# A change to a kernel

A Trainium2 kernel in raw Bass. Each change is traced through the code before it is run; then its result is given, and at the end why.

## The inputs

From the reference program:

~~~python
kernel_name = 'mk_vit_tower_d1_tok_img768_r4_a41bc5'
~~~

The reference program's inputs, by name, type and shape:

~~~text
x: float32 [16, 3, 96, 96]
L0_tok_conv_w: float32 [192, 3, 16, 16]
L0_tok_conv_b: float32 [192]
L0_tok_pos_table: float32 [1024, 192]
L0_attn_w_in: float32 [576, 192]
L0_attn_w_out: float32 [192, 192]
L0_ffn_Wg: float32 [128, 192]
L0_ffn_e_bias: float32 [128]
L0_ffn_W_gate_up: float32 [128, 192, 928]
L0_ffn_W_down: float32 [128, 464, 192]
L0_ffn_Wsg: float32 [192, 928]
L0_ffn_Wsu: float32 [192, 928]
L0_ffn_Wsd: float32 [928, 192]
~~~

## The kernel

This version passes the check below. Parts that the changes do not touch are left out, as marked.

~~~python
from contextlib import ExitStack
import numpy as np
import concourse.bass as bass
from concourse import mybir
F32 = mybir.dt.float32
BF16 = mybir.dt.bfloat16
I32 = mybir.dt.int32
U32 = mybir.dt.uint32
ALU = mybir.AluOpType
ACT = mybir.ActivationFunctionType
AX = mybir.AxisListType
RMAX = bass.bass_isa.ReduceOp.max
IMAGES, CHANNELS, SIDE, PATCH = 16, 3, 96, 16
GRID = SIDE // PATCH
SEQ = GRID * GRID
TOKENS = IMAGES * SEQ
PIXELS = CHANNELS * PATCH * PATCH
PIX_CHUNKS = PIXELS // 128
D = 192
HALF = D // 2
TABLE_SIDE = 32
BUSY_LOAD, BUSY_NORM, BUSY_BATCH, BUSY_NORM2, BUSY_ITEMS = 6, 16, 10, 18, 3
TT = 96
NT = TOKENS // TT
HEADS, HD = 12, 16
HEADS_HALF = HEADS // 2
PAIRS = IMAGES // 2
DVE_PAIRS, POOL_PAIRS = 2, 3
BN_BY_DVE = 3
SLOT = 64
ROW = HEADS * SEQ
REP = 3
GROUPS = HEADS // REP
E, TOPK, CAP, INNER = 128, 6, 192, 464
WIDE = 2 * INNER
DOWN_FULL = 3
DOWN_REST = INNER - DOWN_FULL * 128
KEPT_MAX = TOKENS * TOPK
XROWS = KEPT_MAX + TT
XCOLS = D + 2
ITEMS_MAX = E + KEPT_MAX // (TT + 1)
PASSES_MAX = ITEMS_MAX // 2 + 1
STEPS, LAG = 2 * NT, 2
RANKS_STEP, TABLES_STEP = 2, 4
POOL_STEPS, POOL_AMID, DVE_FROM_TILE = 6, 2, 3
TABLE = ITEMS_MAX + 7
RING = 4
NOWHERE = 65536.0
TAKEN = -1e30
ROUTE_SCALE = 2.5
MAGIC = 12582912.0
QMAX = 127.0
TINY = 1e-8
EPS = 1e-5
C_IDENT = 0
C_BEFORE = 128
C_ONES = 256
C_POS = 384
C_COUNT = C_POS + TOKENS
C_HEADK = C_COUNT + TABLE
C_HEADV = C_HEADK + HEADS_HALF * SEQ
C_INDEX = C_HEADV + REP * SEQ
C_END = C_INDEX + 3
def constants():
    c = np.zeros((128, C_END), np.float32)
    c[:, C_IDENT:C_IDENT + 128] = np.eye(128)
    c[:, C_BEFORE:C_BEFORE + 128] = np.triu(np.ones((128, 128)), 1)
    c[:, C_ONES:C_ONES + 128] = 1
    for t in range(TOKENS):
        down, across = t % SEQ // GRID, t % GRID
        quarter = 2 * (down // (GRID // 2)) + across // (GRID // 2)
        c[SEQ // 4 * quarter + down % (GRID // 2) * (GRID // 2) + across % (GRID // 2), C_POS + t] = 1
    c[SEQ, C_POS:C_POS + TOKENS] = 1
    c[:, C_COUNT:C_COUNT + TABLE] = np.arange(TABLE)
    for p in range(HALF):
        h = p // HD
        c[p, C_HEADK + h * SEQ:C_HEADK + (h + 1) * SEQ] = 1
        c[p, C_HEADV + h % REP * SEQ:C_HEADV + (h % REP + 1) * SEQ] = 1
    c[:, C_INDEX] = np.arange(128)
    c[:, C_INDEX + 2] = np.arange(128) + TOKENS
    return c
def table_steps():
    edges = np.arange(1.0 / TABLE_SIDE, 1.0, 1.0 / TABLE_SIDE, dtype=np.float32)
    at = np.arange(0.0, 1.0 - 1e-6, 1.0 / GRID, dtype=np.float32)
    return [int(v) for v in np.searchsorted(edges, at, side="right")]
def vit_tower(nc, patches, conv_w, conv_b, pos_table, w_in, w_out, w_gate, e_bias,
              w_gate_up, w_down, ws_gate, ws_up, ws_down, consts, out):
    steps = table_steps()
    x_rows = nc.dram_tensor("x_rows", [XROWS, XCOLS], F32).ap()
    sums = [nc.dram_tensor(name, [TOKENS + TT, D], F32).ap() for name in ("sums_even", "sums_odd")]
    with ExitStack() as ctx:
        def sem(name):
            return ctx.enter_context(nc.semaphore(name))
        def keep(name, shape, dt=F32):
            return ctx.enter_context(nc.sbuf_tensor(name, shape, dt))
        cst = keep("cst", [128, C_END])
        ident = cst[:, C_IDENT:C_IDENT + 128]
        before = cst[:, C_BEFORE:C_BEFORE + 128]
        ones = cst[:, C_ONES:C_ONES + 128]
        count = cst[:, C_COUNT:C_COUNT + TABLE]
        ident_b = keep("ident_b", [128, 128], BF16)
        before_b = keep("before_b", [128, 128], BF16)
        ones_b = keep("ones_b", [128, 128], BF16)
        h = keep("h", [TT, NT, D])
        wg = keep("wg", [HALF, 2, E])
        bias = keep("bias", [TT, E])
        sh_gu = keep("sh_gu", [HALF, 2, 2, WIDE])
        sh_d = keep("sh_d", [128, 2, DOWN_FULL + 1, D])
        stat = keep("stat", [TT, NT, 6])
        mv = keep("mv", [TT, NT, 2])
        nrm = keep("nrm", [TT, 4, NT])
        zrow = keep("zrow", [TT, XCOLS])
        am = keep("am", [128, 12])
        gm = keep("gm", [128, 12])
        sc = keep("sc", [128, 40])
        magic = keep("magic", [128, 1])
        minus_magic = keep("minus_magic", [128, 1])
        spare = keep("spare", [1, 1])
        idle = keep("idle", [128, 512], BF16)
        ps = ctx.enter_context(nc.psum_tensor("ps", [128, 8, 512], F32))
        def bank_b(i, n):
            return ps[:, i, 0:n // 2].bitcast(BF16)
        with ExitStack() as part:
            def attn(name, shape, dt=F32):
                return part.enter_context(nc.sbuf_tensor(name, shape, dt))
            xp = attn("xp", [128, NT, PIX_CHUNKS, TT])
            cw = attn("cw", [128, PIX_CHUNKS, D])
            pos = attn("pos", [SEQ + 1, D])
            z = attn("z", [TT, NT, D])
            zT = attn("zT", [HALF, 2, TOKENS])
            wi = attn("wi", [HALF, 2, 3 * D])
            wi_q = attn("wi_q", [HALF, 2, 3 * D])
            wo = attn("wo", [HALF, 2, D])
            wo_q = attn("wo_q", [HALF, 2, D], BF16)
            qkv = attn("qkv", [HALF, 6, TOKENS])
            qk = qkv[:, 0:4, :]
            v_q = attn("v_q", [HALF, 2, TOKENS], BF16)
            v_rep = attn("v_rep", [HALF, 2, IMAGES, REP * SEQ], BF16)
            q_q = attn("q_q", [HALF, 2, IMAGES, SLOT], BF16)
            k_q = attn("k_q", [HALF, 2, TOKENS], BF16)
            k_blk = attn("k_blk", [HALF, 2, IMAGES, HEADS_HALF * SEQ], BF16)
            sums_in = attn("sums_in", [TT, 2, NT, D])
            v_blk = attn("v_blk", [REP * SEQ, IMAGES, D], BF16)
            s = attn("s", [128, PAIRS, ROW])
            row = attn("row", [128, 4, PAIRS * HEADS])
            a_q = attn("a_q", [128, PAIRS, ROW], BF16)
            aT = attn("aT", [REP * SEQ, PAIRS, GROUPS, 2, SLOT], BF16)
            headk_b = attn("headk_b", [HALF, HEADS_HALF * SEQ], BF16)
            headv_b = attn("headv_b", [HALF, REP * SEQ], BF16)
            c_t = attn("c_t", [128, PAIRS, D])
            c_q = attn("c_q", [128, PAIRS, D], BF16)
            cT = attn("cT", [HALF, 2, TOKENS], BF16)
            zq = qk[:, 0:2, :].rearrange("p a (b c) -> p (a b) c", c=D)
            y_t = qk[:, 2:4, :].rearrange("p a (b c) -> p (a b) c", c=D)
            r = sums_in[:, 0, :, :]
            cen = sums_in[:, 1, :, :]
            sq = s[0:TT, 0:3, 0:2 * D].rearrange("p a (b c) -> p a b c", b=2)
            bn = s[0:TT, 4, 0:2 * D].rearrange("p (a c) -> p a c", a=2)
            bn2 = s[0:TT, 5, 0:2 * D].rearrange("p (a c) -> p a c", a=2)
            peak = s[0:TT, 6, 0:2 * D].rearrange("p (a c) -> p a c", a=2)
        def moe(name, shape, dt=F32):
            return ctx.enter_context(nc.sbuf_tensor(name, shape, dt))
        z2 = moe("z2", [TT, NT, D])
        z2T = moe("z2T", [HALF, 2, TOKENS])
        sig = moe("sig", [TT, NT, E])
        choice = moe("choice", [TT, NT, E])
        top = moe("top", [TT, NT, 8])
        topi = moe("topi", [TT, NT, 8], U32)
        topf = moe("topf", [TT, NT, 8])
        mask = moe("mask", [TT, NT, E], BF16)
        place = moe("place", [TT, NT, E])
        base_row = moe("base_row", [TT, E])
        late = moe("late", [TT, NT, E])
        pick = moe("pick", [TT, 2, TOPK, E])
        weight = moe("weight", [TT, NT, TOPK])
        dest = moe("dest", [TT, NT, TOPK])
        dest_i = moe("dest_i", [TT, NT, TOPK], I32)
        wsum = moe("wsum", [TT, 3, NT])
        pairs = moe("pairs", [TT, NT, TOPK, XCOLS])
        ecol = moe("ecol", [128, 16])
        ecol_b = moe("ecol_b", [128, 4], BF16)
        kept_b = moe("kept_b", [128, TT], BF16)
        lim_col = moe("lim_col", [128, 2, TT])
        oh = moe("oh", [128, 4, TABLE])
        tab = moe("tab", [1, 6, TABLE], I32)
        past = moe("past", [1, TABLE])
        limit = moe("limit", [TT, TABLE + 1])
        r_gu = moe("r_gu", [HALF, RING, 2 * WIDE])
        r_d = moe("r_d", [128, RING, (DOWN_FULL + 1) * D])
        xt = moe("xt", [TT, 2, XCOLS])
        xT = moe("xT", [HALF, 2, TT])
        silu_g = moe("silu_g", [TT, INNER])
# ... lines 193 to 206 left out
        def col(i, p=128):
            return sc[0:p, i:i + 1]
# ... lines 209 to 230 left out
        r_ready, mean_done, cen_ready, sq_ready, sq_done = sem("r_ready"), sem("mean_done"), sem("cen_ready"), sem("sq_ready"), sem("sq_done")
# ... lines 232 to 241 left out
        def both(name):
            return [sem(name + "_even"), sem(name + "_odd")]
# ... lines 244 to 253 left out
        dve_chain = sem("dve_chain")
        def half_rows(dram, a):
            rows = TOKENS // 2
            return dram[a * rows:(a + 1) * rows, :].rearrange("(t p) d -> p t d", p=TT)
        def half_tiles(a):
            return slice(a * NT // 2, (a + 1) * NT // 2)
        def shared_turned(n):
            return (4, innerT) if n == STEPS - 1 else (2, sh_iT)
        def product_ready(n):
            return (sh_in_ready[0], n + 1) if n < POOL_STEPS else (sh_in_ready[1], n - POOL_STEPS + 1)
# ... lines 264 to 267 left out
        def load_positions(engine, a):
            run = step * (quarter_side - 1) + 1
            table = pos_table.rearrange("(a r b c) d -> a b r c d", a=2, r=half_side, b=2)
            for b in range(2):
                first = quarter_side ** 2 * (2 * a + b)
                engine.dma_start(pos[first:first + quarter_side ** 2, :], table[a, b, 0:run:step, 0:run:step, :]).then_inc(ld_pos[a], 16)
        @block.sync
        def _(sp):
            sp.dma_start(cw[:], conv_w).then_inc(ld_conv, 16)
            for t in range(NT):
                sp.dma_start(xp[:, t, :, :], patches[:, t, :, :]).then_inc(ld_pix[t], 16)
            sp.dma_start(wi[:], w_in).then_inc(ld_wi, 16)
            sp.dma_start(wo[:], w_out).then_inc(ld_wo, 16)
            sp.dma_start(cst[:, 0:C_POS], consts[:, 0:C_POS]).then_inc(ld_const, 16)
            sp.dma_start(cst[:, C_COUNT:C_END], consts[:, C_COUNT:C_END]).then_inc(ld_const, 16)
            for i in range(2):
                part = slice(i * INNER, (i + 1) * INNER)
                sp.dma_start(sh_gu[:, i, :, 0:INNER], ws_gate[:, part].rearrange("(c p) n -> p c n", p=HALF)).then_inc(ld_shared, 16)
                sp.dma_start(sh_gu[:, i, :, INNER:WIDE], ws_up[:, part].rearrange("(c p) n -> p c n", p=HALF)).then_inc(ld_shared, 16)
                full = ws_down[i * INNER:i * INNER + DOWN_FULL * 128, :]
                sp.dma_start(sh_d[:, i, 0:DOWN_FULL, :], full.rearrange("(c p) n -> p c n", p=128)).then_inc(ld_shared, 16)
                sp.dma_start(sh_d[0:DOWN_REST, i, DOWN_FULL, :], ws_down[i * INNER + DOWN_FULL * 128:(i + 1) * INNER, :]).then_inc(ld_shared, 16)
            sp.wait_ge(tables_ready, 1)
            sp.wait_ge(rows_zeroed, 16)
            expert_pairs = sp.value_load(tab[0:1, 4, 1:2], min_val=1, max_val=E // 2)
            def load_expert(order, j):
                expert = sp.value_load(tab[0:1, 2, bass.ds(order, 1)], min_val=0, max_val=E - 1)
                free_at = sp.value_load(tab[0:1, 3, bass.ds(order, 1)], min_val=1, max_val=ITEMS_MAX + 2)
                sp.wait_ge(yy_done, free_at)
                sp.nop()
                slot = (order + 1) % RING
                sp.dma_start(r_gu[:, bass.ds(slot, 1), :].rearrange("p a (c n) -> p (a c) n", c=2),
                             w_gate_up[bass.ds(expert, 1)].rearrange("a (c p) n -> p (a c) n", p=HALF)).then_inc(gu_loaded[j], 16)
                sp.dma_start(r_d[:, bass.ds(slot, 1), 0:DOWN_FULL * D].rearrange("p a (c n) -> p (a c) n", n=D),
                             w_down[bass.ds(expert, 1), 0:DOWN_FULL * 128, :].rearrange("a (c p) n -> p (a c) n", p=128)).then_inc(d_loaded[j], 16)
                sp.dma_start(r_d[0:DOWN_REST, bass.ds(slot, 1), DOWN_FULL * D:(DOWN_FULL + 1) * D].rearrange("p a n -> p (a n)"),
                             w_down[bass.ds(expert, 1), DOWN_FULL * 128:INNER, :].rearrange("a p n -> p (a n)")).then_inc(rest_loaded[j], 16)
            def expert_landed(j, loads):
                for part in (d_loaded, rest_loaded, gu_loaded):
                    sp.wait_ge(part[j], 16 * loads)
                sp.sem_inc(weights_ready, 1)
            load_expert(0, 0)
            with sp.Fori(0, expert_pairs) as i:
                load_expert(2 * i + 1, 1)
                expert_landed(0, i + 1)
                load_expert(2 * i + 2, 0)
                expert_landed(1, i + 1)
            expert_landed(0, expert_pairs + 1)
            passes = sp.value_load(tab[0:1, 4, 2:3], min_val=1, max_val=PASSES_MAX)
            evens = sp.value_load(tab[0:1, 4, 3:4], min_val=1, max_val=ITEMS_MAX // 2 + 1)
            for j in range(2):
                sp.wait_ge(y_added[j], 16 * (evens, passes)[j] + 16)
                sp.nop()
                for a in range(2):
                    sp.dma_start(last[:, j, half_tiles(a), :], half_rows(sums[j], a)).then_inc(last_loaded[a][j], 16)
            sp.wait_ge(last_added, 1)
            sp.dma_start(half_rows(out, 0), last[:, 0, half_tiles(0), :]).then_inc(stored[0], 16)
            sp.wait_ge(x_loaded[1], 16 * passes + 16)
            sp.wait_ge(y_added[0], 16 * passes + 16)
            sp.sem_inc(all_landed, 1)
            for a in range(2):
                sp.wait_ge(stored[a], 16)
# ... lines 330 to 340 left out
            def all_max(first, width=1):
                n[0] += 1
                pool.wait_ge(amax, n[0])
                pool.partition_all_reduce(gm[:, first:first + width], am[:, first:first + width], 128, RMAX).then_inc(gmax, 1)
# ... lines 345 to 371 left out
            def shared_product(n):
                pool.wait_ge(sh_silu, n + 1)
                pool.wait_ge(sh_u_ready, n + 1)
                if n >= LAG:
                    pool.wait_ge(sh_T_done, n - LAG + 1)
                pool.tensor_tensor(sh_i[:, n % LAG, :], sh_g[:, n % LAG, :], sh_u[:, n % LAG, :], ALU.mult).then_inc(sh_in_ready[0], 1)
            for n in range(POOL_STEPS - POOL_AMID):
                shared_product(n)
            pool.wait_ge(rows_zeroed, 16)
            pool.wait_ge(zcopy_ready, TOPK)
            for i in range(NT):
                pool.wait_ge(pairs_ready, i + 1)
                for k in range(TOPK):
                    pool.indirect_dma_start(x_rows[:, :], bass.IndirectOffsetOnAxis(dest_i[:, i, k:k + 1], 0),
                                            pairs[:, i, k, :], None, bounds_check=XROWS - 1, oob_is_err=False).then_inc(scattered, 16)
                    if i < POOL_AMID and k == 2:
                        shared_product(POOL_STEPS - POOL_AMID + i)
            pool.wait_ge(tables_ready, 1)
            pool.wait_ge(sums_stored, 16)
            passes = pool.value_load(tab[0:1, 4, 2:3], min_val=1, max_val=PASSES_MAX)
            last_row = pool.to_reg(TOKENS + TT - 1)
            with pool.Fori(0, passes) as i:
                now = pool.snap(i + 1)
                soon = pool.snap(i + 2)
                for j in range(2):
                    q = 1 - j
                    pool.wait_ge(y_added[q], 16 * now)
                    pool.wait_ge(y_ready[q], (now, soon)[j])
                    pool.sem_inc(y_taken, 1)
                    pool.indirect_dma_start(sums[q][:, :], bass.IndirectOffsetOnAxis(goal[:, q:q + 1], 0), yrow[:, q, :], None,
                                            bounds_check=last_row, compute_op=ALU.add).then_inc(y_added[q], 16)
        @block.scalar
        def _(act):
            act.dma_start(cst[0:SEQ + 1, C_POS:C_COUNT], consts[0:SEQ + 1, C_POS:C_COUNT]).then_inc(ld_pos[0], 16)
            load_positions(act, 0)
            act.dma_start(wg[:], w_gate).then_inc(ld_wg, 16)
            act.dma_start(bias[:], e_bias.partition_broadcast(TT)).then_inc(ld_wg, 16)
            act.wait_ge(zeroed, 6)
            act.wait_ge(scaled, 1)
            act.activation(wi_q[:], wi[:], ACT.Identity, bias=magic[0:HALF, :], scale=col(WI_I, HALF)).then_inc(wi_shift, 1)
            act.wait_ge(scaled, 2)
            act.activation(wo[:], wo[:], ACT.Identity, bias=magic[0:HALF, :], scale=col(WO_I, HALF)).then_inc(wo_shift, 1)
            for i in range(3):
                act.wait_ge(conv_done, i + 1)
                act.activation(h[:, 2 * i:2 * i + 2, :], ps[0:TT, i, 0:2 * D].rearrange("p (a c) -> p a c", a=2), ACT.Copy).then_inc(h_ready, 1)
            act.wait_ge(var_ready, 1)
            act.activation(nrm[:, 1, :], nrm[:, 0, :], ACT.Sqrt).then_inc(std_ready, 1)
            for g in range(4):
                half, kc = g // 2, g % 2
                act.wait_ge(zT_done, g + 1)
                act.activation(zT[:, kc, half * 288:(half + 1) * 288], ps[0:HALF, 3 + g, 0:288], ACT.Copy).then_inc(zT_ready, 1)
            def out_of_psum(g):
                m, half = g // 2, g % 2
                act.wait_ge(proj_done, g + 1)
                act.activation(qkv[:, m, half * 288:(half + 1) * 288], ps[0:HALF, g % 8, 0:288], ACT.Copy).then_inc(proj_copied, 1)
            for g in range(8):
                out_of_psum(g)
            act.wait_ge(scaled, 4)
            for c in range(2):
                for first, inverse in ((2, K_I), (0, Q_I)):
                    act.activation(qkv[:, first + c, :], qkv[:, first + c, :], ACT.Identity, bias=magic[0:HALF, :], scale=col(inverse, HALF)).then_inc(qk_shift, 1)
                if c == 0:
                    for g in range(8, 12):
                        out_of_psum(g)
            for p in range(PAIRS):
                act.wait_ge(s_done, p + 1)
                act.activation(s[:, p, :], ps[:, p, 0:ROW], ACT.Copy).then_inc(s_copied, 1)
            act.wait_ge(v_scaled, 1)
            act.activation(qkv[:, 4:6, :], qkv[:, 4:6, :], ACT.Identity, bias=magic[0:HALF, :], scale=col(V_I, HALF)).then_inc(v_shift, 1)
            act.wait_ge(v_shift, 1)
            for kc in range(2):
                act.activation(v_q[:, kc, :], qkv[:, 4 + kc, :], ACT.Identity, bias=minus_magic[0:HALF, :]).then_inc(v_rounded, 1)
            act.activation(spare[:], zrow[0:1, 0:1], ACT.Exp)
            act.wait_ge(scaled, 5)
            for p in range(DVE_PAIRS, PAIRS):
                act.activation(s[:, p, :], s[:, p, :], ACT.Identity, bias=magic[:, :], scale=col(S_I)).then_inc(s_shift, 1)
            for p in range(PAIRS):
                act.wait_ge(s_diff, p + 1)
                act.activation(s[:, p, :], s[:, p, :], ACT.Exp, scale=col(S_S)).then_inc(e_done, 1)
            for i in range(4):
                act.wait_ge(v_turned, i + 1)
                act.activation(v_blk[:, 4 * i:4 * i + 4, :], bank_b(4 + i, 4 * D)[0:REP * SEQ, :].rearrange("p (b c) -> p b c", b=4), ACT.Copy).then_inc(vblk_ready, 1)
            for p in range(PAIRS):
                act.wait_ge(aT_done, p + 1)
                act.activation(aT[:, p, :, :, 0:SEQ],
                               bank_b(p % 4, 512)[0:REP * SEQ, :].rearrange("p (g i q) -> p g i q", g=GROUPS, i=2)[:, :, :, 0:SEQ],
                               ACT.Copy).then_inc(aT_ready, 1)
            act.wait_ge(scaled, 3)
            act.activation(zq, z[:, :, :], ACT.Identity, bias=magic[0:TT, :], scale=col(Z_I, TT)).then_inc(z_shift, 1)
            act.wait_ge(scaled, 7)
            for p in range(0, PAIRS, 2):
                act.activation(c_t[:, p:p + 2, :], ps[:, 4 + p // 2, 0:2 * D].rearrange("p (a c) -> p a c", a=2),
                               ACT.Identity, bias=magic[:, :], scale=col(C_I)).then_inc(c_shift, 1)
            for p in range(PAIRS):
                act.wait_ge(cT_done, p + 1)
                act.activation(cT[:, :, 2 * p * SEQ:2 * (p + 1) * SEQ].rearrange("p c (i q) -> p c i q", i=2),
                               bank_b(p % 4, 256)[0:HALF, :].rearrange("p (c i q) -> p c i q", c=2, i=2)[:, :, :, 0:SEQ],
                               ACT.Copy).then_inc(cT_ready, 1)
            act.wait_ge(scaled, 8)
            for i in range(3):
                act.activation(y_t[:, 2 * i:2 * i + 2, :], ps[0:TT, 4 + i, 0:2 * D].rearrange("p (a c) -> p a c", a=2),
                               ACT.Identity, bias=magic[0:TT, :], scale=col(Y_I, TT)).then_inc(y_shift, 1)
            act.activation(spare[:], zrow[0:1, 0:1], ACT.Sqrt)
            for i in range(3):
                act.wait_ge(cen_ready, i + 1)
                act.activation(sq[:, i, :, :], cen[:, 2 * i:2 * i + 2, :], ACT.Square).then_inc(sq_ready, 1)
            act.wait_ge(var_ready, 2)
            act.activation(bn[:, 1, :], bn[:, 0, :], ACT.Sqrt).then_inc(std_ready, 1)
            act.wait_ge(scaled, 9)
            later = slice(BN_BY_DVE, NT)
            act.activation(cen[:, later, :], cen[:, later, :], ACT.Identity, bias=magic[0:TT, :], scale=col(R_I, TT)).then_inc(bn_rounded, 1)
            act.wait_ge(bn_rounded, 1)
            act.activation(cen[:, later, :], cen[:, later, :], ACT.Identity, bias=minus_magic[0:TT, :]).then_inc(bn_rounded, 1)
            act.wait_ge(var_ready, 3)
            act.activation(nrm[:, 1, :], nrm[:, 0, :], ACT.Sqrt).then_inc(std_ready, 1)
            for g in range(4):
                half, kc = g // 2, g % 2
                act.wait_ge(z2T_done, g + 1)
                act.activation(z2T[:, kc, half * 288:(half + 1) * 288], ps[0:HALF, g, 0:288], ACT.Copy).then_inc(z2T_ready, 1)
            for i in range(2):
                n = 4 if i == 0 else 2
                act.wait_ge(logits_done, i + 1)
                act.activation(sig[:, 4 * i:4 * i + n, :], ps[0:TT, 4 + i, 0:n * E].rearrange("p (a c) -> p a c", a=n), ACT.Sigmoid).then_inc(sig_ready, 1)
            for n in range(STEPS + LAG):
                m = n - LAG
                if n == STEPS - 1:
                    act.wait_ge(tables_ready, 1)
                    passes = act.value_load(tab[0:1, 4, 2:3], min_val=1, max_val=PASSES_MAX)
                    second_row = act.value_load(tab[0:1, 1, 1:2], min_val=0, max_val=KEPT_MAX)
                if n < STEPS:
                    act.wait_ge(sh_gu_done, 2 * n + 1)
                    if m >= 0:
                        act.wait_ge(*product_ready(m))
                    act.activation(sh_g[:, n % LAG, :], ps[0:TT, 0, 0:INNER], ACT.Silu).then_inc(sh_silu, 1)
                if m >= 0:
                    act.wait_ge(sh_T_done, m + 1)
                    bank, rows_T = shared_turned(m)
                    if 1 <= m < STEPS - 1:
                        act.wait_ge(sh_y_done, m)
                    act.activation(rows_T[:, 0:DOWN_FULL, :], ps[:, bank, 0:DOWN_FULL * TT].rearrange("p (a c) -> p a c", c=TT), ACT.Copy).then_inc(sh_T_ready, 1)
                    act.activation(rows_T[0:DOWN_REST, DOWN_FULL, :], ps[0:DOWN_REST, bank, DOWN_FULL * TT:(DOWN_FULL + 1) * TT], ACT.Copy).then_inc(sh_T_ready, 1)
                if n < STEPS:
                    act.wait_ge(sh_gu_done, 2 * n + 2)
                    act.activation(sh_u[:, n % LAG, :], ps[0:TT, 1, 0:INNER], ACT.Copy).then_inc(sh_u_ready, 1)
                if n < TOPK // 2:
                    for k in (2 * n, 2 * n + 1):
                        act.activation(pairs[:, :, k, 0:D], z2[:, :, :], ACT.Copy).then_inc(zcopy_ready, 1)
                if n == STEPS + LAG - 1:
                    act.wait_ge(scattered, 16 * NT * TOPK)
                    act.dma_start(xt[:, 0, :], x_rows[0:TT, :]).then_inc(first_x, 16)
                if m >= 0 and m % 2:
                    act.wait_ge(sh_y_done, m + 1)
                    act.activation(sh_y[:, m // 2, :], ps[0:TT, 3, 0:D], ACT.Copy).then_inc(sh_y_ready, 1)
            act.dma_start(xt[:, 1, :], x_rows[bass.ds(second_row, TT), :]).then_inc(x_loaded[1], 16)
            act.wait_ge(first_xT, 1)
            act.activation(xT[:, :, :], ps[0:HALF, 4, 0:2 * TT].rearrange("p (a c) -> p a c", a=2), ACT.Copy).then_inc(xT_ready[0], 1)
            act.sem_inc(silu_ready[1], 1)
            act.wait_ge(sums_ready, 1)
            act.dma_start(sums[0][0:TOKENS, :].rearrange("(t p) d -> p t d", p=TT), sh_y[:, :, :]).then_inc(sums_stored, 16)
            with act.Fori(0, passes) as i:
                now = act.snap(i + 1)
                for j in range(2):
                    next_row = act.value_load(tab[0:1, 1, bass.ds(2 * i + (j + 2), 1)], min_val=0, max_val=KEPT_MAX)
                    act.wait_ge(g_done[j], now)
                    act.wait_ge(inner_ready[1 - j], now)
                    act.activation(silu_g[:], ps[0:TT, 0, 0:INNER], ACT.Silu).then_inc(silu_ready[j], 1)
                    act.wait_ge(noted[j], now)
                    act.nop()
                    act.dma_start(xt[:, j, :], x_rows[bass.ds(next_row, TT), :]).then_inc(x_loaded[j], 16)
                    act.wait_ge(xT_done[1 - j], now)
                    act.activation(xT[:, :, :], ps[0:HALF, 4, 0:2 * TT].rearrange("p (a c) -> p a c", a=2), ACT.Copy).then_inc(xT_ready[1 - j], 1)
            act.wait_ge(last_added, 2)
            act.dma_start(half_rows(out, 1), last[:, 0, half_tiles(1), :]).then_inc(stored[1], 16)
        @block.tensor
        def _(pe):
            def keep_busy(times):
                for _ in range(times):
                    pe.matmul(ps[:, 7, :], idle[:, 0:128], idle[:, :], start=True, stop=True)
            pe.wait_ge(idle_ready, 1)
            keep_busy(BUSY_LOAD)
            pe.sem_inc(yy_done, 1)
            pe.wait_ge(ld_conv, 16)
            for t in range(NT):
                pe.wait_ge(ld_pix[t], 16)
                dst = ps[0:TT, t // 2, (t % 2) * D:(t % 2 + 1) * D]
                for c in range(PIX_CHUNKS):
                    pe.matmul(dst, xp[:, t, c, :], cw[:, c, :], start=(c == 0), stop=False)
                if t == 0:
                    pe.wait_ge(ld_pos[0], 16 * 3)
                    pe.wait_ge(ld_pos[1], 16 * 3)
                mm = pe.matmul(dst, cst[0:SEQ + 1, C_POS + t * TT:C_POS + (t + 1) * TT], pos[:, :], start=False, stop=True)
                if t % 2:
                    mm.then_inc(conv_done, 1)
            def turned(src, first_bank, ready, done):
                for g in range(4):
                    half, kc = g // 2, g % 2
                    pe.wait_ge(ready, 3 * half + 3)
                    for j in range(3):
                        mm = pe.transpose(ps[0:HALF, first_bank + g, j * TT:(j + 1) * TT],
                                          src[:, 3 * half + j, kc * HALF:(kc + 1) * HALF], ident[0:TT, 0:TT])
                    mm.then_inc(done, 1)
            pe.wait_ge(ld_const, 32)
            keep_busy(BUSY_NORM)
            turned(z, 3, z_ready, zT_done)
            pe.wait_ge(wi_ready, 1)
            pe.wait_ge(zT_ready, 4)
            for g in range(12):
                m, half = g // 2, g % 2
                if g >= 8:
                    pe.wait_ge(proj_copied, g - 7)
                for kc in range(2):
                    mm = pe.matmul(ps[0:HALF, g % 8, 0:288], wi_q[:, kc, m * HALF:(m + 1) * HALF],
                                   zT[:, kc, half * 288:(half + 1) * 288], start=(kc == 0), stop=(kc == 1))
                mm.then_inc(proj_done, 1)
            pe.wait_ge(proj_copied, 12)
            for c in range(2):
                pe.wait_ge(q_ready, c + 1)
                pe.wait_ge(kblk_ready, c + 1)
                for p in range(PAIRS):
                    for b in range(2):
                        mm = pe.matmul(ps[b * SLOT:(b + 1) * SLOT, p, c * 216:(c + 1) * 216],
                                       q_q[:, c, 2 * p + b, :], k_blk[:, c, 2 * p + b, :], start=True, stop=True)
                    if c == 1:
                        mm.then_inc(s_done, 1)
            pe.wait_ge(s_copied, PAIRS)
            pe.wait_ge(consts_b, 4)
            for img in range(IMAGES):
                for kc in range(2):
                    pe.wait_ge(vrep_ready, 2)
                    at = img % 4 * D + kc * HALF
                    mm = pe.transpose(bank_b(4 + img // 4, 4 * D)[0:REP * SEQ, at:at + HALF], v_rep[:, kc, img, :], ident_b[0:HALF, 0:HALF])
                if img % 4 == 3:
                    mm.then_inc(v_turned, 1)
            pe.wait_ge(vblk_ready, 4)
            for p in range(PAIRS + 1):
                if p < PAIRS:
                    pe.wait_ge(a_ready, p + 1)
                    if p >= 4:
                        pe.wait_ge(aT_ready, p - 3)
                    for g in range(GROUPS):
                        mm = pe.transpose(bank_b(p % 4, 512)[0:REP * SEQ, g * 128:(g + 1) * 128],
                                          a_q[:, p, g * REP * SEQ:(g + 1) * REP * SEQ], ident_b[:, :])
                    mm.then_inc(aT_done, 1)
                if p >= 1:
                    q = p - 1
                    pe.wait_ge(aT_ready, q + 1)
                    for b in range(2):
                        for g in range(GROUPS):
                            at = (q % 2) * D + g * REP * HD
                            mm = pe.matmul(ps[b * SLOT:(b + 1) * SLOT, 4 + q // 2, at:at + REP * HD],
                                           aT[:, q, g, b, :], v_blk[:, 2 * q + b, g * REP * HD:(g + 1) * REP * HD],
                                           start=True, stop=True)
                    mm.then_inc(c_done, 1)
            pe.wait_ge(aT_ready, PAIRS)
            for p in range(PAIRS):
                pe.wait_ge(c_ready, p // 2 + 1)
                if p >= 4:
                    pe.wait_ge(cT_ready, p - 3)
                for kc in range(2):
                    mm = pe.transpose(bank_b(p % 4, 256)[0:HALF, kc * 128:(kc + 1) * 128],
                                      c_q[:, p, kc * HALF:(kc + 1) * HALF], ident_b[:, :])
                mm.then_inc(cT_done, 1)
            pe.wait_ge(cT_ready, PAIRS)
            pe.wait_ge(wo_ready, 1)
            for t in range(NT):
                for kc in range(2):
                    mm = pe.matmul(ps[0:TT, 4 + t // 2, (t % 2) * D:(t % 2 + 1) * D], cT[:, kc, t * TT:(t + 1) * TT],
                                   wo_q[:, kc, :], start=(kc == 0), stop=(kc == 1))
                if t % 2:
                    mm.then_inc(y_done, 1)
            keep_busy(BUSY_BATCH)
            for t in range(NT):
                pe.wait_ge(r_ready, t // 2 + 1)
                mm = pe.matmul(ps[0:TT, 7, 0:D], ones[0:TT, 0:TT], r[:, t, :], start=(t == 0), stop=(t == NT - 1))
            mm.then_inc(mean_done, 1)
            for t in range(NT):
                pe.wait_ge(sq_ready, t // 2 + 1)
                mm = pe.matmul(ps[0:TT, 6, 0:D], ones[0:TT, 0:TT], sq[:, t // 2, t % 2, :], start=(t == 0), stop=(t == NT - 1))
            mm.then_inc(sq_done, 1)
            pe.wait_ge(scaled, 9)
            keep_busy(BUSY_NORM2)
            turned(z2, 0, z2_ready, z2T_done)
            pe.wait_ge(z2T_ready, 4)
            pe.wait_ge(ld_wg, 32)
            for t in range(NT):
                for kc in range(2):
                    mm = pe.matmul(ps[0:TT, 4 + t // 4, (t % 4) * E:(t % 4 + 1) * E], z2T[:, kc, t * TT:(t + 1) * TT],
                                   wg[:, kc, :], start=(kc == 0), stop=(kc == 1))
                if t in (3, NT - 1):
                    mm.then_inc(logits_done, 1)
            def shared_gate_up(n, up):
                t, half = n // 2, n % 2
                if n >= 1:
                    pe.wait_ge((sh_silu, sh_u_ready)[up], n)
                for kc in range(2):
                    mm = pe.matmul(ps[0:TT, up, 0:INNER], z2T[:, kc, t * TT:(t + 1) * TT],
                                   sh_gu[:, half, kc, up * INNER:(up + 1) * INNER], start=(kc == 0), stop=(kc == 1))
                mm.then_inc(sh_gu_done, 1)
            def shared_turn(n):
                pe.wait_ge(*product_ready(n))
                bank = shared_turned(n)[0]
                for c in range(DOWN_FULL + 1):
                    rows = 128 if c < DOWN_FULL else DOWN_REST
                    mm = pe.transpose(ps[0:rows, bank, c * TT:(c + 1) * TT], sh_i[:, n % LAG, c * 128:c * 128 + rows], ident[0:TT, 0:TT])
                mm.then_inc(sh_T_done, 1)
            def shared_down(n):
                t, half = n // 2, n % 2
                pe.wait_ge(sh_T_ready, 2 * n + 2)
                if half == 0 and t >= 1:
                    pe.wait_ge(sh_y_ready, t)
                for c in range(DOWN_FULL + 1):
                    rows = 128 if c < DOWN_FULL else DOWN_REST
                    mm = pe.matmul(ps[0:TT, 3, 0:D], shared_turned(n)[1][0:rows, c, :], sh_d[0:rows, half, c, :],
                                   start=(half == 0 and c == 0), stop=(half == 1 and c == DOWN_FULL))
                mm.then_inc(sh_y_done, 1)
            def ranks():
                for t in range(NT):
                    pe.wait_ge(mask_ready, t + 1)
                    for j in range(t):
                        pe.matmul(ps[0:TT, 6 + t // 4, (t % 4) * E:(t % 4 + 1) * E], ones_b[0:TT, 0:TT], mask[:, j, :], start=(j == 0), stop=False)
                    pe.matmul(ps[0:TT, 6 + t // 4, (t % 4) * E:(t % 4 + 1) * E], before_b[0:TT, 0:TT], mask[:, t, :], start=(t == 0), stop=True)
                pe.wait_ge(sig_ready, 2)
                for t in range(NT):
                    mm = pe.matmul(ps[:, 5, 0:1], mask[:, t, :], ones_b[0:TT, 0:1], start=(t == 0), stop=(t == NT - 1))
                mm.then_inc(rank_done, 1)
            def bases():
                pe.wait_ge(kept_ready, 1)
                pe.matmul(ps[0:TT, 5, 128:256], kept_b[:, :], before_b[:, :], start=True, stop=True)
                pe.matmul(ps[:, 5, 256:260], before_b[:, :], ecol_b[:, :], start=True, stop=True).then_inc(base_done, 1)
            def tables():
                pe.wait_ge(hot_ready, 1)
                for dst, value in ((ps[0:1, 4, 0:TABLE], 0), (ps[0:1, 5, 0:TABLE], 1)):
                    for second in range(2):
                        pe.matmul(dst, ecol[:, 8 + 4 * second + value:9 + 4 * second + value], oh[:, second, :],
                                  start=(second == 0), stop=(second == 1))
                pe.matmul(ps[0:1, 5, 256:256 + TABLE], ecol[:, 10:11], oh[:, 2, :], start=True, stop=True)
                pe.matmul(ps[0:1, 4, 256:256 + TABLE], ecol[:, 11:12], oh[:, 3, :], start=True, stop=True)
                pe.matmul(ps[0:1, 6, 0:2], ones[:, 0:1], ecol[:, 4:6], start=True, stop=True)
                pe.matmul(ps[0:TT, 7, 0:TABLE], lim_col[:, 0, :], oh[:, 0, :], start=True, stop=False)
                pe.matmul(ps[0:TT, 7, 0:TABLE], lim_col[:, 1, :], oh[:, 1, :], start=False, stop=True).then_inc(table_done, 1)
            pe.wait_ge(ld_shared, 16 * 8)
            for n in range(STEPS + LAG):
                if n < STEPS:
                    shared_gate_up(n, 0)
                if n == RANKS_STEP + 1:
                    bases()
                if LAG <= n < STEPS + LAG - 1:
                    shared_turn(n - LAG)
                if n < STEPS:
                    shared_gate_up(n, 1)
                if n == STEPS + LAG - 2:
                    pe.wait_ge(tables_ready, 1)
                    shared_turn(STEPS - 1)
                if n >= LAG:
                    shared_down(n - LAG)
                if n == RANKS_STEP:
                    ranks()
                if n == TABLES_STEP:
                    tables()
            def turn_x(j, done):
                for kc in range(2):
                    mm = pe.transpose(ps[0:HALF, 4, kc * TT:(kc + 1) * TT], xt[:, j, kc * HALF:(kc + 1) * HALF], ident[0:TT, 0:TT])
                mm.then_inc(done, 1)
            pe.wait_ge(tables_ready, 1)
            passes = pe.value_load(tab[0:1, 4, 2:3], min_val=1, max_val=PASSES_MAX)
            pe.wait_ge(first_x, 16)
            turn_x(0, first_xT)
            pe.wait_ge(sh_T_ready, 2 * STEPS)
            pe.wait_ge(sh_y_ready, NT)
            pe.wait_ge(bank_zeroed, 1)
            keep_busy(BUSY_ITEMS)
            with pe.Fori(0, passes) as i:
                now = pe.snap(i + 1)
                x_now = pe.snap(16 * now)
                order = [None, None]
                for j in range(2):
                    q = 1 - j
                    order[j] = pe.value_load(tab[0:1, 0, bass.ds(2 * i + j, 1)], min_val=0, max_val=E)
                    gu = r_gu[:, bass.ds(order[j] % RING, 1), :].rearrange("p a n -> p (a n)")
                    pe.wait_ge(weights_ready, order[j])
                    pe.wait_ge(xT_ready[j], now)
                    pe.wait_ge(silu_ready[q], now)
                    for kc in range(2):
                        mm = pe.matmul(ps[0:TT, 0, 0:INNER], xT[:, kc, :], gu[:, kc * WIDE:kc * WIDE + INNER], start=(kc == 0), stop=(kc == 1))
                    mm.then_inc(g_done[j], 1)
                    pe.wait_ge(inner_ready[q], now)
                    for c in range(DOWN_FULL):
                        pe.transpose(ps[:, 2, c * TT:(c + 1) * TT], inner[:, c * 128:(c + 1) * 128], ident[0:TT, 0:TT])
                    pe.transpose(ps[0:DOWN_REST, 2, DOWN_FULL * TT:(DOWN_FULL + 1) * TT], inner[:, DOWN_FULL * 128:INNER],
                                 ident[0:TT, 0:TT]).then_inc(iT_done[q], 1)
                    for kc in range(2):
                        mm = pe.matmul(ps[0:TT, 1, 0:INNER], xT[:, kc, :], gu[:, kc * WIDE + INNER:(kc + 1) * WIDE], start=(kc == 0), stop=(kc == 1))
                    mm.then_inc(u_done[j], 1)
                    pe.wait_ge(x_loaded[q], x_now)
                    turn_x(q, xT_done[q])
                    if j == 0:
                        down = pe.value_load(tab[0:1, 5, bass.ds(2 * i, 1)], min_val=0, max_val=E)
                    else:
                        down = order[0]
                    wd = r_d[:, bass.ds(down % RING, 1), :].rearrange("p a n -> p (a n)")
                    pe.wait_ge(iT_ready[q], now)
                    pe.wait_ge(y_ready[j], now)
                    for c in range(DOWN_FULL + 1):
                        rows = 128 if c < DOWN_FULL else DOWN_REST
                        mm = pe.matmul(ps[0:TT, 3, 0:D], innerT[0:rows, c, :], wd[0:rows, c * D:(c + 1) * D],
                                       start=(c == 0), stop=(c == DOWN_FULL))
                    mm.then_inc(yy_done, 1)
        @block.vector
        def _(dve):
            chain = [0]
            def link(ins):
                chain[0] += 1
                ins.then_inc(dve_chain, 1)
                dve.wait_ge(dve_chain, chain[0])
            scales = [0]
            def scale(first, unit, size, inverse, n):
                scales[0] += 1
                dve.wait_ge(gmax, n)
                if unit is None:
                    link(dve.tensor_scalar(col(T0), gm[:, first:first + 1], TINY, None, ALU.max))
                else:
                    link(dve.tensor_scalar(col(T0), gm[:, first:first + 1], col(unit), TINY, ALU.mult, ALU.max))
                link(dve.tensor_scalar(col(size), col(T0), 1.0 / QMAX, None, ALU.mult))
                link(dve.reciprocal(col(inverse), col(size)))
                if unit is not None:
                    link(dve.tensor_tensor(col(inverse), col(inverse), col(unit), ALU.mult))
            def root(var, std, t1, t2, n):
                dve.wait_ge(std_ready, n)
                link(dve.reciprocal(t1, std))
                link(dve.scalar_tensor_tensor(t2, t1, -0.5, var, ALU.mult, ALU.mult))
                link(dve.tensor_tensor(t2, t2, t1, ALU.mult))
                link(dve.scalar_tensor_tensor(t2, t2, 1.5, t1, ALU.add, ALU.mult))
            dve.memset(idle[:], 0.0).then_inc(idle_ready, 1)
            dve.wait_ge(zeroed, 6)
            dve.wait_ge(ld_wi, 16)
            dve.tensor_reduce(am[0:HALF, 0:1], wi[:], AX.XY, ALU.max, apply_absolute_value=True).then_inc(amax, 1)
            dve.wait_ge(ld_wo, 16)
            dve.tensor_reduce(am[0:HALF, 1:2], wo[:], AX.XY, ALU.max, apply_absolute_value=True).then_inc(amax, 1)
            scale(0, None, WI_S, WI_I, 1)
            dve.sem_inc(scaled, 1)
            scale(1, None, WO_S, WO_I, 2)
            dve.sem_inc(scaled, 1)
            dve.wait_ge(wi_shift, 1)
            dve.tensor_scalar(wi_q[:], wi_q[:], MAGIC, None, ALU.subtract).then_inc(wi_ready, 1)
            dve.wait_ge(wo_shift, 1)
            dve.tensor_scalar(wo_q[:], wo[:], MAGIC, None, ALU.subtract).then_inc(wo_ready, 1)
# ... lines 818 to 837 left out
            dve.wait_ge(z_ready, NT)
            dve.tensor_reduce(am[0:TT, 2:3], z[:], AX.XY, ALU.max, apply_absolute_value=True).then_inc(amax, 1)
            scale(2, None, Z_S, Z_I, 3)
            dve.sem_inc(scaled, 1)
            def largest(g):
                dve.wait_ge(proj_copied, g + 1)
                dve.tensor_reduce(row[0:HALF, 3, g:g + 1], qkv[:, g // 2, (g % 2) * 288:(g % 2 + 1) * 288], AX.X, ALU.max, apply_absolute_value=True).then_inc(proj_max, 1)
            for g in range(8):
                largest(g)
# ... lines 847 to 869 left out
            for p in range(PAIRS):
# ... lines 871 to 873 left out
                dve.wait_ge(s_copied, p + 1)
                dve.tensor_reduce(row[:, 1, p:p + 1], s[:, p, :], AX.X, ALU.max, apply_absolute_value=True).then_inc(s_max, 1)
            dve.wait_ge(s_max, PAIRS)
            dve.tensor_reduce(am[:, 6:7], row[:, 1, 0:PAIRS], AX.X, ALU.max).then_inc(amax, 1)
            def row_max(p):
                return dve.tensor_reduce(row[:, 0, p * HEADS:(p + 1) * HEADS], s[:, p, :].rearrange("p (h k) -> p h k", h=HEADS), AX.X, ALU.max)
# ... lines 880 to 920 left out
            for p in range(0, PAIRS, 2):
                dve.wait_ge(c_done, p + 2)
                ins = dve.tensor_reduce(row[:, 0, p // 2:p // 2 + 1], ps[:, 4 + p // 2, 0:2 * D], AX.X, ALU.max, apply_absolute_value=True)
            link(ins)
            dve.tensor_reduce(am[:, 8:9], row[:, 0, 0:4], AX.X, ALU.max).then_inc(amax, 1)
# ... lines 926 to 933 left out
            for i in range(3):
                dve.wait_ge(y_done, i + 1)
                ins = dve.tensor_reduce(row[0:TT, 1, i:i + 1], ps[0:TT, 4 + i, 0:2 * D], AX.X, ALU.max, apply_absolute_value=True)
            link(ins)
            dve.tensor_reduce(am[0:TT, 9:10], row[0:TT, 1, 0:3], AX.X, ALU.max).then_inc(amax, 1)
# ... lines 939 to 952 left out
            dve.wait_ge(cen_ready, 3)
            link(dve.tensor_reduce(peak[:, 0, :], cen.rearrange("p t d -> p d t"), AX.X, ALU.max, apply_absolute_value=True))
            dve.wait_ge(sq_done, 1)
            dve.tensor_scalar(bn[:, 0, :], ps[0:TT, 6, 0:D], 1.0 / TOKENS, EPS, ALU.mult, ALU.add).then_inc(var_ready, 1)
# ... lines 957 to 969 left out
            def shared_product(n):
                dve.wait_ge(sh_silu, n + 1)
                dve.wait_ge(sh_u_ready, n + 1)
                dve.wait_ge(sh_T_done, n - LAG + 1)
                dve.tensor_tensor(sh_i[:, n % LAG, :], sh_g[:, n % LAG, :], sh_u[:, n % LAG, :], ALU.mult).then_inc(sh_in_ready[1], 1)
# ... lines 975 to 998 left out
            def chosen(slot, values, into):
                for k in range(TOPK):
                    ins = dve.scalar_tensor_tensor(pick[:, slot, k, :], count[0:TT, 0:E], topf[:, t, k:k + 1], values[:, t, :],
                                                   ALU.is_equal, ALU.mult, accum_out=into[:, t, k:k + 1])
                return ins
# ... lines 1004 to 1125 left out
_NAMES = ["patches", "conv_w", "conv_b", "pos_table", "w_in", "w_out", "w_gate", "e_bias",
          "w_gate_up", "w_down", "ws_gate", "ws_up", "ws_down", "consts"]
def kernel(x, L0_tok_conv_w, L0_tok_conv_b, L0_tok_pos_table, L0_attn_w_in, L0_attn_w_out, L0_ffn_Wg,
# ... lines 1129 to 1131 left out
    def halves(w):
        return np.ascontiguousarray(np.asarray(w).T.reshape(2, HALF, -1).transpose(1, 0, 2))
# ... lines 1134 to 1145 left out
    for name, a in zip(_NAMES, values):
        arrays[f"in_{name}"] = np.ascontiguousarray(a)
        args.append(nc.dram_tensor(f"in_{name}", a.shape, mybir.dt.from_np(a.dtype), kind="ExternalInput").ap())
    out = nc.dram_tensor("out_h", (IMAGES, SEQ, D), F32, kind="ExternalOutput").ap()
# ... lines 1150 to 1153 left out
~~~

## The check

Each version is built for the chip and then run in the instruction-level simulator with its race detector on. The run must end, and the outputs must be finite and agree with the reference within bounds. A version can fail by a data race, a semaphore race, a deadlock, NaN or inf, wrong values, a read of memory that it has not written, or a refusal by the build. The simulator fills memory that was never written with NaN and refuses most reads of bytes that still belong to an earlier tile.

## Change 1, to the kernel above

~~~diff
--- before.py
+++ after.py
@@ -19,7 +19,7 @@
 D = 192
 HALF = D // 2
 TABLE_SIDE = 32
-BUSY_LOAD, BUSY_NORM, BUSY_BATCH, BUSY_NORM2, BUSY_ITEMS = 6, 16, 10, 18, 3
+BUSY_LOAD, BUSY_NORM, BUSY_BATCH, BUSY_MEAN, BUSY_NORM2, BUSY_ITEMS = 6, 16, 10, 4, 18, 3
 TT = 96
 NT = TOKENS // TT
 HEADS, HD = 12, 16
@@ -544,9 +544,9 @@
             act.dma_start(half_rows(out, 1), last[:, 0, half_tiles(1), :]).then_inc(stored[1], 16)
         @block.tensor
         def _(pe):
-            def keep_busy(times):
+            def keep_busy(times, bank=7):
                 for _ in range(times):
-                    pe.matmul(ps[:, 7, :], idle[:, 0:128], idle[:, :], start=True, stop=True)
+                    pe.matmul(ps[:, bank, :], idle[:, 0:128], idle[:, :], start=True, stop=True)
             pe.wait_ge(idle_ready, 1)
             keep_busy(BUSY_LOAD)
             pe.sem_inc(yy_done, 1)
@@ -644,6 +644,7 @@
                 pe.wait_ge(r_ready, t // 2 + 1)
                 mm = pe.matmul(ps[0:TT, 7, 0:D], ones[0:TT, 0:TT], r[:, t, :], start=(t == 0), stop=(t == NT - 1))
             mm.then_inc(mean_done, 1)
+            keep_busy(BUSY_MEAN, 3)
             for t in range(NT):
                 pe.wait_ge(sq_ready, t // 2 + 1)
                 mm = pe.matmul(ps[0:TT, 6, 0:D], ones[0:TT, 0:TT], sq[:, t // 2, t % 2, :], start=(t == 0), stop=(t == NT - 1))
~~~

### Trace

1. Hunk by hunk.
   - Constants: the tuple gains `BUSY_MEAN = 4`; six names, six values.
   - `keep_busy(times, bank=7)`: the destination becomes `ps[:, bank, :]`; the operands stay `idle[:, 0:128]` and `idle[:, :]`.
   - New call `keep_busy(BUSY_MEAN, 3)` between `mm.then_inc(mean_done, 1)` and the square-sum loop. It writes PSUM bank 3, all 128 partitions, 512 columns, four times, with no semaphore.

2. Constants and default. The unpacking gives NORM2 = 18 and ITEMS = 3 as before, so BUSY_LOAD, BUSY_NORM, BUSY_BATCH, BUSY_NORM2 and BUSY_ITEMS keep their values and bank 7. `bank` is a parameter of the function. The later `bank = shared_turned(n)[0]` is local to `shared_turn`, so no name is disturbed.

3. Operand legality. The stationary operand is [128,128] bf16 and the moving operand [128,512] bf16. The output is 512 fp32 = 2048 bytes, exactly one bank, at partition 0. `ps` is [128, 8, 512], so index 3 is in bounds. This is the same form as the bank 7 call.

4. Who writes `idle` first? `dve.memset(idle[:], 0.0).then_inc(idle_ready, 1)`, and PE runs `pe.wait_ge(idle_ready, 1)` at its start. `idle` comes from `keep` on the outer context, so no `part` tensor shares its bytes. No printed line writes it again. The read is closed.

5. Does another engine still read bank 3 when the new matmuls run? The earlier users follow.
   - Scores: p=3 writes bank 3; ACT copies `ps[:, p, 0:ROW]` and increments `s_copied`; PE waits `pe.wait_ge(s_copied, PAIRS)`, i.e. 8.
   - `zT` groups: g=0 uses bank 3+0; PE waits `zT_ready` 4.
   - Projections: g=3 and g=11 use g%8 = 3; PE waits `proj_copied` 12.
   - aT: p=3 and p=7 use bank 3; PE waits `aT_ready` 8.
   - cT: p=3 and p=7 use bank 3 through `bank_b(p % 4, 256)`. ACT's read carries `.then_inc(cT_ready, 1)`, and PE runs `pe.wait_ge(cT_ready, PAIRS)` before the output projection.
   
   The increments sit on the ACT instructions that read, so a count of 8 means the read of p=7 is complete. The new matmuls come after that wait in PE order.

6. Does anything touch bank 3 after that wait and before the new matmuls end? The output projection uses `4 + t // 2`, banks 4 to 6. ACT's `y_shift` reads 4+i, i=0..2. DVE's maxima read the same banks. The mean goes to bank 7 and the squares to bank 6. DVE's printed variance read is `ps[0:TT, 6, 0:D]`. DVE lines between the maxima and the variance are left out; the printed lines give bank 3 no content that DVE could want there, as cT was its last product.

7. Is the mean's consumer hit? A default call would put a PE write on bank 7 while the mean is being read after `mean_done`, a collision the Trainium skill (PSUM page) describes for two engines on one bank and quadrant. The argument 3 moves the write to another bank, and no bank 7 write is added.

8. Next bank 3 writer: `turned(z2, 0, z2_ready, z2T_done)`, g=3, bank 0+3, columns 0:288. That is on PE. The PSUM page orders matmul writes on PE by issue, so the transpose lands after the zeros. ACT reads g=3 only after `act.wait_ge(z2T_done, 4)`, 0:288 of 96 partitions, all written by the three transposes.

9. Could the set `has_written` bits spoil a later sum? Each idle matmul has start=True and leaves bits set over bank 3. The shared down product in bank 3 begins with `start=(half == 0 and c == 0)`, which clears the bank over the quadrants of its 96 partitions. The item loop uses start=(c == 0). The z2 transposes do not accumulate with one another; even an added residue would be 0.0, because `idle` is zero. The mean group is closed at t=5 and sits in bank 7, so its bits are untouched.

10. Progress and neighbours. The new matmuls wait on nothing and signal nothing, so no count shifts. `mean_done` is attached to the mean's own last matmul, before them. The squares only issue later, still behind `sq_ready` 1, 1, 2, 2, 3, 3. DVE's mean work does not wait on the squares' start, so no cycle arises. A later DVE write tied to `bank_zeroed` is left out (kernel partly left out); PE waits for it only before the item loop, and DVE waits for `sq_done` first, which follows the new matmuls.

11. Weighing: no fault found. The riskiest new access is the bank 3 write against ACT's copy of cT for p=7, and `pe.wait_ge(cT_ready, PAIRS)` closes it. The later bank 3 use is ordered on PE itself. The forecast is a pass with unchanged values.

Verdict before the run: it passes the check (chance of passing: 95 in 100).

### Result

The version passed the check.

## Why change 1 passed

A near version failed with a data race:

~~~text
PsumBankConflict: PSUM bank conflict (core 0): DVE READ(ps) and the earlier PE WRITE(ps) both use PSUM bank 7, partitions 0-31, and nothing orders them: the earlier instruction is PE instruction #308 and engine DVE is only synchronized with PE instructions through #304.
Prior Instruction I-1355 :  PE Matmult out=[dt.float32@ps_set+3584:[[4096, 128], [1, 512]]] in=[dt.bfloat16@idle_set:[[512, 128], [1, 512]], dt.bfloat16@idle_set:[[512, 128], [1, 128]]] start_tensor_calc=True stop_tensor_calc=True tile_size=(128, 128) tile_position=(0, 0) 
[cut]
~~~

From that version to this one:

~~~diff
--- before.py
+++ after.py
@@ -545,7 +545,7 @@
         @block.tensor
         def _(pe):
-            def keep_busy(times):
+            def keep_busy(times, bank=7):
                 for _ in range(times):
-                    pe.matmul(ps[:, 7, :], idle[:, 0:128], idle[:, :], start=True, stop=True)
+                    pe.matmul(ps[:, bank, :], idle[:, 0:128], idle[:, :], start=True, stop=True)
             pe.wait_ge(idle_ready, 1)
             keep_busy(BUSY_LOAD)
@@ -645,5 +645,5 @@
                 mm = pe.matmul(ps[0:TT, 7, 0:D], ones[0:TT, 0:TT], r[:, t, :], start=(t == 0), stop=(t == NT - 1))
             mm.then_inc(mean_done, 1)
-            keep_busy(BUSY_MEAN)
+            keep_busy(BUSY_MEAN, 3)
             for t in range(NT):
                 pe.wait_ge(sq_ready, t // 2 + 1)
~~~

The weak point is the gap after `mm.then_inc(mean_done, 1)`. From there DVE may read the mean in bank 7, and the four added matmuls come after that increment and signal nothing, so a wait on `mean_done` does not cover them. The argument in `keep_busy(BUSY_MEAN, 3)` moves them to `ps[:, 3, :]`.

The near version called `keep_busy(BUSY_MEAN)`. Its message shows a PE write from `idle` at `ps_set+3584`, which is 7 × 512, so bank 7. DVE was synchronized through PE #304 and the write was #308: four unordered instructions, equal to `BUSY_MEAN`. The DVE instruction is cut from the message and its code is left out; it is likely the mean's read after `mean_done`.

Bank 3 is free. Its last foreign reader is ACT's copy into `cT`, and `pe.wait_ge(cT_ready, PAIRS)` stands earlier on PE. The output projection and squares use banks 4 to 6. The next printed bank 3 writer is `turned(z2, 0, z2_ready, z2T_done)`, on PE too, and ACT waits `z2T_done`.

The deciding rule is from the PSUM page and the message: two engines on one bank and quadrant need an order. The page says the chip raises `PSUM_COLLISION`. This version on a chip: not run.

The trace in hindsight. The forecast was right. Step 5 decided it, with `pe.wait_ge(cT_ready, PAIRS)` as the closing line, and step 7 named the bank 7 hazard that the near version's message shows. Step 6 rested partly on left-out DVE lines when it took it that DVE wants nothing in bank 3, and step 10 when it described DVE's mean work and placed the `bank_zeroed` write after `sq_done`. The pass shows that in the simulator the unprinted lines make no conflict with bank 3 and no stall. It settles nothing about the chip.

To carry over. When filler matmuls without a semaphore are added after a matmul that signals a result, check that they avoid the bank the woken engine reads, and that every earlier reader of the bank they do use is behind a wait already on PE.
